# A change to a kernel

A Trainium2 kernel in Tile. Each change is traced through the code before it is run; then its result is given, and at the end why.

## The inputs

From the reference program:

~~~python
kernel_name = 'mk_rec_standalone_d1_rec_4c84f0'
~~~

The reference program's inputs, by name, type and shape:

~~~text
r_history: int32 [16384, 100]
r_target: int32 [16384]
L0_rec_near_pois: int32 [50000, 32]
L0_rec_E_in: float32 [50001, 32]
L0_rec_E_out: float32 [50001, 32]
L0_rec_E_hist: float32 [50001, 64]
L0_rec_E_tgt: float32 [50001, 64]
L0_rec_W1: float32 [128, 128]
L0_rec_b1: float32 [128]
L0_rec_W2: float32 [1, 128]
~~~

## The kernel

This version passes the check below.

~~~python
import math
from contextlib import ExitStack
import concourse.bass as bass
import concourse.tile as tile
from concourse import mybir
from concourse.bass import ds
from concourse.masks import make_identity
from concourse._compat import with_exitstack
F32 = mybir.dt.float32
I32 = mybir.dt.int32
U8 = mybir.dt.uint8
E = mybir.EngineType
AF = mybir.ActivationFunctionType
ALU = mybir.AluOpType
AX = mybir.AxisListType
P = 128
ITEMS = 50001
K = 32
G = 32
DE = 64
D = 128
HID = 128
B = 16384
L = 100
EPS = 1e-8
NSUB = 17
NITER = -(-ITEMS // (P * NSUB))
ROWS = NITER * P * NSUB
UC = B // P
BSUB = 4
LG = 4
NG = L // LG
W = 1 + D
LAG = 3
M = 2
HBUF = 20
@with_exitstack
def kernel_body(
    ctx: ExitStack,
    tc: tile.TileContext,
    history: bass.AP,
    target: bass.AP,
    near: bass.AP,
    egeo: bass.AP,
    ehist: bass.AP,
    etgt: bass.AP,
    w1: bass.AP,
    b1: bass.AP,
    w2: bass.AP,
    out: bass.AP,
):
    nc = tc.nc
    const = ctx.enter_context(tc.tile_pool(name="const", bufs=1))
    dram = ctx.enter_context(tc.tile_pool(name="dram", bufs=1, space=bass.MemoryType.DRAM))
    table = dram.tile([ROWS, W], F32, name="table")
    ttab = dram.tile([ROWS, D], F32, name="ttab")
    ident = const.tile([P, P], F32, name="ident")
    make_identity(nc, ident)
    ones = const.tile([P, P], F32, name="ones")
    nc.vector.memset(ones, 1.0)
    b1_sb = const.tile([HID, 1], F32, name="b1_sb")
    nc.sync.dma_start(b1_sb, b1.rearrange("(h o) -> h o", o=1))
    w2_sb = const.tile([HID, 1], F32, name="w2_sb")
    nc.sync.dma_start(w2_sb, w2.rearrange("o h -> h o"))
    w1_sb = const.tile([HID, D], F32, name="w1_sb")
    nc.sync.dma_start(w1_sb, w1)
    w1T = const.tile([D, HID], F32, name="w1T")
    pick = const.tile([HID, NG, NG], F32, name="pick")
    nc.vector.memset(pick, 0.0)
    for g in range(NG):
        nc.vector.tensor_copy(pick[:, g, g : g + 1], w2_sb)
    with tc.tile_pool(name="wps", bufs=1, space=bass.MemoryType.PSUM) as wps:
        w1_ps = wps.tile([D, HID], F32, name="w1_ps")
        nc.tensor.transpose(w1_ps, w1_sb, ident)
        nc.vector.tensor_copy(w1T, w1_ps)
    scale = 1.0 / math.sqrt(G)
    near_v = near.rearrange("(i p j) k -> i p j k", p=P, j=NSUB)
    egeo_v = egeo.rearrange("(i p j) d -> i p j d", p=P, j=NSUB)
    ehist_v = ehist.rearrange("(i p j) d -> i p j d", p=P, j=NSUB)
    table_v = table.rearrange("(i p j) d -> i p j d", p=P, j=NSUB)
    ttab_v = ttab.rearrange("(i p j) d -> i p j d", p=P, j=NSUB)
    nc.scalar.dma_start(ttab[0 : ITEMS - 1, 0:DE], etgt[0 : ITEMS - 1, :])
    nc.scalar.dma_start(ttab[ITEMS - 1 : ITEMS, 0:DE], etgt[ITEMS - 1 : ITEMS, :])
    with (
        tc.manual_schedule(engines={E.Activation, E.DVE, E.SP}),
        tc.tile_pool(name="n_in", bufs=2) as n_in,
        tc.tile_pool(name="n_v", bufs=4) as n_v,
        tc.tile_pool(name="n_p", bufs=1) as n_p,
        tc.tile_pool(name="n_s", bufs=3) as n_s,
        tc.tile_pool(name="n_ps", bufs=2, space=bass.MemoryType.PSUM) as n_ps,
    ):
        its = {}
        subs = {}
        def load(it):
            nidx = n_in.tile([P, NSUB, K], I32, name="nidx")
            nc.sync.dma_start(nidx, near_v[it])
            own = n_in.tile([P, NSUB, 2 * G], F32, name="own")
            nc.sync.dma_start(own, egeo_v[it])
            row = n_in.tile([P, NSUB, W + G], F32, name="row")
            nc.sync.dma_start(row[:, :, 1 : 1 + DE], ehist_v[it])
            its[it] = (nidx, own, row)
        def gather(b):
            v = n_v.tile([P, M, K, 2, G], F32, name="v")
            subs[b]["v"] = v
            for m, s in enumerate(subs[b]["tiles"]):
                it, j = divmod(s, NSUB)
                if j == NSUB // 2 and it + 1 < NITER:
                    load(it + 1)
                nidx = its[it][0]
                for k in range(K):
                    nc.gpsimd.indirect_dma_start(
                        out=v[:, m, k].rearrange("p t d -> p (t d)"),
                        out_offset=None,
                        in_=egeo,
                        in_offset=bass.IndirectOffsetOnAxis(ap=nidx[:, j, k : k + 1], axis=0),
                    )
        def products(b):
            n = len(subs[b]["tiles"])
            v = subs[b]["v"][:, 0:n]
            own_ps = n_ps.tile([P, M, 1, 2 * G], F32, name="own_ps")
            for m, s in enumerate(subs[b]["tiles"]):
                it, j = divmod(s, NSUB)
                nc.scalar.copy(own_ps[:, m, 0, :], its[it][1][:, j, :])
            prod = n_p.tile([P, M, K, 2, G], F32, name="prod")
            nc.vector.tensor_tensor(
                prod[:, 0:n].rearrange("p m k t d -> p m k (t d)"),
                v.rearrange("p m k t d -> p m k (t d)"),
                own_ps[:, 0:n].to_broadcast([P, n, K, 2 * G]),
                ALU.mult,
            )
            sc = n_s.tile([P, M, 2, K], F32, name="sc")
            nc.vector.tensor_reduce(
                sc[:, 0:n].rearrange("p m t k -> p m k t"), prod[:, 0:n], AX.X, ALU.add
            )
            top = n_s.tile([P, M, 2], F32, name="top")
            nc.vector.tensor_reduce(top[:, 0:n], sc[:, 0:n], AX.X, ALU.max)
            nc.vector.tensor_scalar(top[:, 0:n], top[:, 0:n], -scale, None, ALU.mult)
            ex = n_ps.tile([P, M, 2, K], F32, name="ex")
            tot = n_s.tile([P, M, 2, 1], F32, name="tot")
            for m in range(n):
                for t in range(2):
                    nc.scalar.activation(
                        ex[:, m, t, :],
                        sc[:, m, t, :],
                        AF.Exp,
                        bias=top[:, m, t : t + 1],
                        scale=scale,
                        accum_out=tot[:, m, t, :],
                    )
            subs[b]["ex"] = (ex, tot)
        def attended(b):
            n = len(subs[b]["tiles"])
            ex, tot = subs[b]["ex"]
            wv = n_p.tile([P, M, 2, G, K], F32, name="wv")
            for m in range(n):
                for t in range(2):
                    nc.vector.tensor_tensor(
                        wv[:, m, t].rearrange("p d k -> p k d"),
                        subs[b]["v"][:, m, :, t, :],
                        ex[:, m, t, :].rearrange("p (k o) -> p k o", o=1).to_broadcast([P, K, G]),
                        ALU.mult,
                    )
            nc.vector.reciprocal(tot[:, 0:n], tot[:, 0:n])
            att = n_s.tile([P, M, 2, G], F32, name="att")
            nc.vector.tensor_reduce(att[:, 0:n], wv[:, 0:n], AX.X, ALU.add)
            for m, s in enumerate(subs[b]["tiles"]):
                it, j = divmod(s, NSUB)
                nc.vector.tensor_tensor(
                    its[it][2][:, j, 1 + DE : W].rearrange("p (t d) -> p t d", t=2),
                    att[:, m],
                    tot[:, m].to_broadcast([P, 2, G]),
                    ALU.mult,
                )
        def finish(b):
            for s in subs.pop(b)["tiles"]:
                it, j = divmod(s, NSUB)
                row = its[it][2]
                if j == NSUB - 1 or (it == NITER - 1 and j == NSUB - 2):
                    j0 = NSUB - 1 if it == NITER - 1 and j == NSUB - 1 else 0
                    js = slice(j0, j + 1)
                    nc.scalar.copy(row[:, js, W : W + G], row[:, js, 1 + DE : 1 + DE + G])
                    nc.vector.tensor_reduce(row[:, js, 0], row[:, js, 1:W], AX.X, ALU.add)
                    nc.scalar.dma_start(
                        ttab_v[it][:, js, DE:D], row[:, js, 1 + DE + G : W + G]
                    )
                    nc.scalar.dma_start(table_v[it][:, js, :], row[:, js, 0:W])
                if j == NSUB - 1:
                    del its[it]
        NT = NITER * NSUB
        batches = [range(s, min(s + M, NT)) for s in range(0, NT, M)]
        load(0)
        for b in range(len(batches) + 3):
            if b < len(batches):
                subs[b] = {"tiles": batches[b]}
                gather(b)
            if 0 <= b - 2 < len(batches):
                attended(b - 2)
            if 0 <= b - 1 < len(batches):
                products(b - 1)
            if 0 <= b - 3:
                finish(b - 3)
    num = const.tile([P, UC], F32, name="num")
    den = const.tile([P, UC], F32, name="den")
    tsum = const.tile([P, UC], F32, name="tsum")
    tsq = const.tile([P, UC], F32, name="tsq")
    hist_v = history.rearrange("(p i j) l -> i p j l", p=P, j=BSUB)
    tidx = const.tile([P, UC], I32, name="tidx")
    nc.scalar.dma_start(tidx, target.rearrange("(p c) -> p c", p=P))
    tidf = const.tile([P, UC], F32, name="tidf")
    nc.vector.tensor_copy(tidf, tidx)
    with (
        tc.manual_schedule(engines={E.PE, E.Activation, E.DVE, E.SP, E.Pool}),
        tc.tile_pool(name="u_in", bufs=4) as u_in,
        tc.tile_pool(name="u_t", bufs=3) as u_t,
        tc.tile_pool(name="u_h", bufs=HBUF) as u_h,
        tc.tile_pool(name="u_x", bufs=6) as u_x,
        tc.tile_pool(name="u_z", bufs=6) as u_z,
        tc.tile_pool(name="u_s", bufs=3) as u_s,
        tc.tile_pool(name="ps_t", bufs=3, space=bass.MemoryType.PSUM) as ps_t,
        tc.tile_pool(name="ps_z", bufs=3, space=bass.MemoryType.PSUM) as ps_z,
        tc.tile_pool(name="ps_s", bufs=2, space=bass.MemoryType.PSUM) as ps_s,
    ):
        users, hists = {}, {}
        rows, hT, xT, z = {}, {}, {}, {}
        def history_of(i):
            hists[i] = u_in.tile([P, BSUB, L], I32, name="hidx")
            nc.sync.dma_start(hists[i], hist_v[i])
        def target_rows(c):
            t = u_t.tile([P, D], F32, name="t")
            nc.gpsimd.indirect_dma_start(
                out=t,
                out_offset=None,
                in_=ttab[0:ITEMS, :],
                in_offset=bass.IndirectOffsetOnAxis(ap=tidx[:, c : c + 1], axis=0),
            )
            users[c] = {"t": t, "hidx": hists[c // BSUB][:, c % BSUB, :]}
        def target_work(c):
            u = users[c]
            t = u["t"]
            tT_ps = ps_t.tile([P, LG, P], F32, name="hT_ps")
            nc.tensor.transpose(tT_ps[:, 0, :], t, ident)
            tT = u_t.tile([D, 1, P], F32, name="tT")
            nc.vector.tensor_copy(tT[:, 0, :], tT_ps[:, 0, :])
            u["tT"] = tT
            nc.vector.tensor_reduce(tsum[:, c : c + 1], t, AX.X, ALU.add)
            junk = u_t.tile([P, D], F32, name="junk")
            nc.scalar.activation(junk, t, AF.Square, accum_out=tsq[:, c : c + 1])
            keep = u_s.tile([P, L], F32, name="keep")
            idf = u_s.tile([P, L], F32, name="idf")
            nc.vector.tensor_copy(idf, u["hidx"])
            nc.vector.tensor_scalar(keep, idf, 0.0, None, ALU.not_equal)
            nc.vector.scalar_tensor_tensor(
                keep, idf, tidf[:, c : c + 1], keep, ALU.not_equal, ALU.mult
            )
            u["keep"] = keep
            u["hsum"] = u_s.tile([P, L], F32, name="hsum")
        def gather(s):
            c, g = divmod(s, NG)
            rows[s] = u_h.tile([P, LG, W], F32, name="h")
            for q in range(LG):
                l = g * LG + q
                nc.gpsimd.indirect_dma_start(
                    out=rows[s][:, q, :],
                    out_offset=None,
                    in_=table,
                    in_offset=bass.IndirectOffsetOnAxis(
                        ap=users[c]["hidx"][:, l : l + 1], axis=0
                    ),
                )
        def turn(s):
            c, g = divmod(s, NG)
            hT[s] = ps_t.tile([P, LG, P], F32, name="hT_ps")
            for q in range(LG):
                nc.tensor.transpose(hT[s][:, q, :], rows[s][:, q, 1:W], ident)
        def times_target(s):
            c, g = divmod(s, NG)
            xT[s] = u_x.tile([D, LG, P], F32, name="xT")
            nc.vector.tensor_tensor(
                xT[s], hT.pop(s), users[c]["tT"].to_broadcast([D, LG, P]), ALU.mult
            )
        def sums(s):
            c, g = divmod(s, NG)
            nc.vector.tensor_copy(
                users[c]["hsum"][:, g * LG : (g + 1) * LG],
                rows.pop(s)[:, :, 0:1].rearrange("p q o -> p (q o)"),
            )
        def hidden(s):
            z_ps = ps_z.tile([HID, LG, P], F32, name="z_ps")
            nc.tensor.matmul(z_ps, w1T, xT.pop(s), start=True, stop=True)
            z[s] = u_z.tile([HID, LG, P], F32, name="z")
            nc.scalar.activation(z[s], z_ps, AF.Relu, bias=b1_sb)
        def scored(s):
            c, g = divmod(s, NG)
            if g == 0:
                users[c]["bank"] = ps_s.tile([NG, LG, P], F32, name="bank")
            nc.tensor.matmul(
                users[c]["bank"], pick[:, g, :], z.pop(s), start=g == 0, stop=g == NG - 1
            )
        def weights(c):
            flat = u_t.tile([NG, LG, P], F32, name="flat")
            nc.scalar.copy(flat, users[c].pop("bank"))
            users[c]["flat"] = flat
        def exponents(c):
            flat = users[c].pop("flat")
            score = ps_t.tile([P, LG, P], F32, name="hT_ps")
            for q in range(LG):
                nc.tensor.transpose(score[:, q, 0:NG], flat[:, q, :], ident[0:NG, 0:NG])
            users[c]["ea"] = u_s.tile([P, L], F32, name="ea")
            nc.scalar.activation(
                users[c]["ea"].rearrange("p (g q) -> p q g", q=LG), score[:, :, 0:NG], AF.Exp
            )
        def ended(c):
            u = users.pop(c)
            ea = u["ea"]
            nc.vector.tensor_tensor(ea, ea, u["keep"], ALU.mult)
            nc.vector.tensor_reduce(den[:, c : c + 1], ea, AX.X, ALU.add)
            nc.vector.tensor_tensor(ea, ea, u["hsum"], ALU.mult)
            nc.vector.tensor_reduce(num[:, c : c + 1], ea, AX.X, ALU.add)
        last = UC * NG
        history_of(0)
        history_of(1)
        target_rows(0)
        target_work(0)
        for s in range(last + 2 * LAG + 6):
            c, g = divmod(s, NG)
            if s < last:
                if g == 0 and c % BSUB == 2 and 0 < c // BSUB and c // BSUB + 1 < UC // BSUB:
                    history_of(c // BSUB + 1)
                if g == 5 and c + 1 < UC:
                    target_rows(c + 1)
                gather(s)
                turn(s)
                sums(s)
                times_target(s)
            if 0 <= s - LAG < last:
                hidden(s - LAG)
            if 0 <= s - 2 * LAG < last:
                scored(s - 2 * LAG)
            if s < last and g == 15 and c + 1 < UC:
                target_work(c + 1)
            done, left = divmod(s - 2 * LAG - NG, NG)
            if 0 <= done < UC and left == 0:
                weights(done)
            if 0 <= done < UC and left == 1:
                exponents(done)
            if 0 <= done < UC and left == 4:
                ended(done)
    with (
        tc.tile_pool(name="f_s", bufs=1) as f_s,
        tc.tile_pool(name="f_p", bufs=1, space=bass.MemoryType.PSUM) as f_p,
    ):
        root = f_s.tile([P, UC], F32, name="root")
        nc.scalar.activation(root, den, AF.Sqrt)
        part = f_s.tile([P, UC], F32, name="part")
        nc.vector.reciprocal(root, root)
        nc.vector.tensor_tensor(part, num, root, ALU.mult)
        psum1 = f_s.tile([P, 1], F32, name="psum1")
        nc.vector.tensor_reduce(psum1, part, AX.X, ALU.add)
        s_ps = f_p.tile([P, 1], F32, name="s_ps")
        nc.tensor.matmul(s_ps, ones, psum1, start=True, stop=True)
        s = f_s.tile([P, 1], F32, name="s")
        nc.vector.tensor_copy(s, s_ps)
        n1 = f_s.tile([P, 1], F32, name="n1")
        nc.vector.tensor_tensor(n1, s, s, ALU.mult)
        nc.vector.tensor_scalar(n1, n1, float(D), EPS * EPS, ALU.mult, ALU.max)
        nc.scalar.activation(n1, n1, AF.Sqrt)
        n2 = f_s.tile([P, UC], F32, name="n2")
        nc.vector.tensor_scalar(n2, tsq, EPS * EPS, None, ALU.max)
        nc.scalar.activation(n2, n2, AF.Sqrt)
        nc.vector.tensor_scalar(n2, n2, n1, None, ALU.mult)
        pred = f_s.tile([P, UC], F32, name="pred")
        nc.vector.tensor_scalar(pred, tsum, s, None, ALU.mult)
        nc.vector.reciprocal(n2, n2)
        nc.vector.tensor_tensor(pred, pred, n2, ALU.mult)
        res = f_s.tile([P, UC], F32, name="res")
        nc.scalar.activation(res, pred, AF.Sigmoid)
        nc.sync.dma_start(out.rearrange("(p c) -> p c", p=P), res)
def kernel(
    r_history,
    r_target,
    L0_rec_near_pois,
    L0_rec_E_in,
    L0_rec_E_out,
    L0_rec_E_hist,
    L0_rec_E_tgt,
    L0_rec_W1,
    L0_rec_b1,
    L0_rec_W2,
):
    import numpy as _np
    import concourse.bacc as _bacc
    import concourse.tile as _tile
    from concourse import mybir as _mybir
    from concourse.bass_utils import run_bass_kernel_spmd as _run
    near = _np.asarray(L0_rec_near_pois)
    pad = _np.full((ROWS - near.shape[0], K), ITEMS - 1, dtype=near.dtype)
    egeo = _np.zeros((ROWS, 2 * G), dtype=_np.asarray(L0_rec_E_in).dtype)
    egeo[:ITEMS, :G] = L0_rec_E_in
    egeo[:ITEMS, G:] = L0_rec_E_out
    ehist = _np.zeros((ROWS, DE), dtype=_np.asarray(L0_rec_E_hist).dtype)
    ehist[:ITEMS] = L0_rec_E_hist
    given = {
        "history": r_history,
        "target": r_target,
        "near": _np.concatenate([near, pad], axis=0),
        "egeo": egeo,
        "ehist": ehist,
        "etgt": L0_rec_E_tgt,
        "w1": L0_rec_W1,
        "b1": L0_rec_b1,
        "w2": L0_rec_W2,
    }
    nc = _bacc.Bacc("TRN2", target_bir_lowering=False, num_devices=1)
    arrays, args = {}, []
    for name, a in given.items():
        a = _np.ascontiguousarray(a)
        arrays[f"in_{name}_dram"] = a
        args.append(
            nc.dram_tensor(
                f"in_{name}_dram", a.shape, _mybir.dt.from_np(a.dtype), kind="ExternalInput"
            ).ap()
        )
    args.append(nc.dram_tensor("out_0_dram", (B,), F32, kind="ExternalOutput").ap())
    with _tile.TileContext(nc) as tc:
        kernel_body(tc, *args)
    r = _run(nc, [arrays], core_ids=[0])
    return r.results[0]["out_0_dram"]
~~~

## The check

Each version is built for the chip and then run in the instruction-level simulator with its race detector on. The run must end, and the outputs must be finite and agree with the reference within bounds. A version can fail by a data race, a semaphore race, a deadlock, NaN or inf, wrong values, a read of memory that it has not written, or a refusal by the build. The simulator fills memory that was never written with NaN and refuses most reads of bytes that still belong to an earlier tile. Tile gives a tile its slot at its first write; tiles of one tag take their slots in the order in which the code first writes them, while other ready work may be reordered; a deadlock over slots is found when the kernel is built.

## Change 1, to the kernel above

~~~diff
--- before.py
+++ after.py
@@ -8,7 +8,7 @@
 from concourse._compat import with_exitstack
 F32 = mybir.dt.float32
 I32 = mybir.dt.int32
-U8 = mybir.dt.uint8
+U16 = mybir.dt.uint16
 E = mybir.EngineType
 AF = mybir.ActivationFunctionType
 ALU = mybir.AluOpType
@@ -30,8 +30,8 @@
 BSUB = 4
 LG = 4
 NG = L // LG
-W = 1 + D
-LAG = 3
+W = D + 1
+LS = 4
 M = 2
 HBUF = 20
 @with_exitstack
@@ -96,9 +96,10 @@
             nc.sync.dma_start(nidx, near_v[it])
             own = n_in.tile([P, NSUB, 2 * G], F32, name="own")
             nc.sync.dma_start(own, egeo_v[it])
-            row = n_in.tile([P, NSUB, W + G], F32, name="row")
-            nc.sync.dma_start(row[:, :, 1 : 1 + DE], ehist_v[it])
-            its[it] = (nidx, own, row)
+            row = n_in.tile([P, NSUB, D + G], F32, name="row")
+            nc.sync.dma_start(row[:, :, 0:DE], ehist_v[it])
+            half = n_in.tile([P, NSUB, W], F32, name="half")
+            its[it] = (nidx, own, row, half)
         def gather(b):
             v = n_v.tile([P, M, K, 2, G], F32, name="v")
             subs[b]["v"] = v
@@ -166,7 +167,7 @@
             for m, s in enumerate(subs[b]["tiles"]):
                 it, j = divmod(s, NSUB)
                 nc.vector.tensor_tensor(
-                    its[it][2][:, j, 1 + DE : W].rearrange("p (t d) -> p t d", t=2),
+                    its[it][2][:, j, DE:D].rearrange("p (t d) -> p t d", t=2),
                     att[:, m],
                     tot[:, m].to_broadcast([P, 2, G]),
                     ALU.mult,
@@ -174,16 +175,21 @@
         def finish(b):
             for s in subs.pop(b)["tiles"]:
                 it, j = divmod(s, NSUB)
-                row = its[it][2]
+                row, half = its[it][2:]
                 if j == NSUB - 1 or (it == NITER - 1 and j == NSUB - 2):
                     j0 = NSUB - 1 if it == NITER - 1 and j == NSUB - 1 else 0
                     js = slice(j0, j + 1)
-                    nc.scalar.copy(row[:, js, W : W + G], row[:, js, 1 + DE : 1 + DE + G])
-                    nc.vector.tensor_reduce(row[:, js, 0], row[:, js, 1:W], AX.X, ALU.add)
-                    nc.scalar.dma_start(
-                        ttab_v[it][:, js, DE:D], row[:, js, 1 + DE + G : W + G]
-                    )
-                    nc.scalar.dma_start(table_v[it][:, js, :], row[:, js, 0:W])
+                    nc.scalar.copy(row[:, js, D : D + G], row[:, js, DE : DE + G])
+                    nc.vector.tensor_reduce(half[:, js, D], row[:, js, 0:D], AX.X, ALU.add)
+                    for b2 in range(2):
+                        nc.vector.tensor_copy(
+                            half[:, js, b2 * DE : b2 * DE + DE].bitcast(U16),
+                            row[:, js, 0:D].bitcast(U16).rearrange(
+                                "p j (d b) -> p j b d", b=2
+                            )[:, :, b2, :],
+                        )
+                    nc.scalar.dma_start(ttab_v[it][:, js, DE:D], row[:, js, DE + G : D + G])
+                    nc.scalar.dma_start(table_v[it][:, js, :], half[:, js, :])
                 if j == NSUB - 1:
                     del its[it]
         NT = NITER * NSUB
@@ -213,15 +219,16 @@
         tc.tile_pool(name="u_in", bufs=4) as u_in,
         tc.tile_pool(name="u_t", bufs=3) as u_t,
         tc.tile_pool(name="u_h", bufs=HBUF) as u_h,
-        tc.tile_pool(name="u_x", bufs=6) as u_x,
+        tc.tile_pool(name="u_b", bufs=4) as u_b,
+        tc.tile_pool(name="u_x", bufs=8) as u_x,
         tc.tile_pool(name="u_z", bufs=6) as u_z,
         tc.tile_pool(name="u_s", bufs=3) as u_s,
-        tc.tile_pool(name="ps_t", bufs=3, space=bass.MemoryType.PSUM) as ps_t,
-        tc.tile_pool(name="ps_z", bufs=3, space=bass.MemoryType.PSUM) as ps_z,
+        tc.tile_pool(name="ps_t", bufs=1, space=bass.MemoryType.PSUM) as ps_t,
+        tc.tile_pool(name="ps_z", bufs=5, space=bass.MemoryType.PSUM) as ps_z,
         tc.tile_pool(name="ps_s", bufs=2, space=bass.MemoryType.PSUM) as ps_s,
     ):
         users, hists = {}, {}
-        rows, hT, xT, z = {}, {}, {}, {}
+        rows, halves, xT, z = {}, {}, {}, {}
         def history_of(i):
             hists[i] = u_in.tile([P, BSUB, L], I32, name="hidx")
             nc.sync.dma_start(hists[i], hist_v[i])
@@ -268,21 +275,26 @@
                     ),
                 )
         def turn(s):
-            c, g = divmod(s, NG)
-            hT[s] = ps_t.tile([P, LG, P], F32, name="hT_ps")
+            halves[s] = u_b.tile([P, LG, 2, P], U16, name="hb")
             for q in range(LG):
-                nc.tensor.transpose(hT[s][:, q, :], rows[s][:, q, 1:W], ident)
-        def times_target(s):
-            c, g = divmod(s, NG)
-            xT[s] = u_x.tile([D, LG, P], F32, name="xT")
-            nc.vector.tensor_tensor(
-                xT[s], hT.pop(s), users[c]["tT"].to_broadcast([D, LG, P]), ALU.mult
-            )
+                nc.sync.dma_start_transpose(
+                    out=halves[s][:, q], in_=rows[s][:, q, 0:D].bitcast(U16)
+                )
         def sums(s):
             c, g = divmod(s, NG)
             nc.vector.tensor_copy(
                 users[c]["hsum"][:, g * LG : (g + 1) * LG],
-                rows.pop(s)[:, :, 0:1].rearrange("p q o -> p (q o)"),
+                rows.pop(s)[:, :, D : D + 1].rearrange("p q o -> p (q o)"),
+            )
+        def times_target(s):
+            c, g = divmod(s, NG)
+            xT[s] = u_x.tile([D, LG, P], F32, name="xT")
+            nc.vector.tensor_copy(
+                xT[s].bitcast(U16).rearrange("p q (u b) -> p q u b", b=2),
+                halves.pop(s).rearrange("p q b u -> p q u b"),
+            )
+            nc.vector.tensor_tensor(
+                xT[s], xT[s], users[c]["tT"].to_broadcast([D, LG, P]), ALU.mult
             )
         def hidden(s):
             z_ps = ps_z.tile([HID, LG, P], F32, name="z_ps")
@@ -321,7 +333,7 @@
         history_of(1)
         target_rows(0)
         target_work(0)
-        for s in range(last + 2 * LAG + 6):
+        for s in range(last + LS + 6):
             c, g = divmod(s, NG)
             if s < last:
                 if g == 0 and c % BSUB == 2 and 0 < c // BSUB and c // BSUB + 1 < UC // BSUB:
@@ -332,13 +344,12 @@
                 turn(s)
                 sums(s)
                 times_target(s)
-            if 0 <= s - LAG < last:
-                hidden(s - LAG)
-            if 0 <= s - 2 * LAG < last:
-                scored(s - 2 * LAG)
+                hidden(s)
+            if 0 <= s - LS < last:
+                scored(s - LS)
             if s < last and g == 15 and c + 1 < UC:
                 target_work(c + 1)
-            done, left = divmod(s - 2 * LAG - NG, NG)
+            done, left = divmod(s - LS - NG, NG)
             if 0 <= done < UC and left == 0:
                 weights(done)
             if 0 <= done < UC and left == 1:
~~~

### Trace

1. The hunks in order.
- `U8` becomes `U16`.
- `W = D + 1` is still 129. `LAG` goes and `LS = 4` comes.
- `load`: `row` is [P,17,160] with `ehist` at 0:64. A new tag `half` [P,17,129] joins `n_in` (bufs 2).
- `attended` writes `row[:, j, 64:128]`.
- `finish`: the sum goes to `half[:, js, 128]`, two U16 copies split low and high halves, and `table` is stored from `half`.
- Pools: new `u_b` (4), `u_x` 8, `ps_t` 1, `ps_z` 5.
- `turn` becomes DMA transposes on the sync queue into `hb` [P,4,2,128] U16.
- `sums` reads column 128. `times_target` re-interleaves the halves and multiplies in place.
- The loop runs `hidden(s)` at once, `scored` at lag 4, and the tail is shortened.

2. Is every byte of `row` written before it is read? Columns 0:64 come from the DMA, 64:128 from `attended`, and 128:160 from `nc.scalar.copy(row[:, js, D : D + G], row[:, js, DE : DE + G])`. The `ttab` store reads 96:160, which is the second attention half followed by the first. The old slice 97:161 held the same thing shifted by one, so `ttab` is unchanged.

3. Is `half` filled correctly? `row[:, js, 0:D].bitcast(U16)` has 256 elements per j. With `(d b)` and b=2, `[:, :, b2, :]` takes 128 elements at step 2.
- For b2=0 the destination is F32 columns 0:64, which are U16 elements 0:128, the low halves.
- For b2=1 it is columns 64:128, U16 elements 128:256, the high halves.
- Column 128 is written by the reduce. All 129 columns are written for `js`.
- The vector engine computes in fp32 and is exact below 2^24, so values up to 65535 survive the copy.
- Offsets are multiples of 2 bytes, which meets the alignment rule.

For it=22 the first store covers j=0..15 and the second j=16. Both write their `half` part before the DMA reads it.

4. Slots for `half`. Tile `half` of it is first written in `finish` at the end of it and released by the `table` DMA on the scalar queue. The tile of it+2 is first written about 17 batches later, so two slots suffice.

5. First-phase SBUF per partition, in bytes.
- `n_in`: nidx 2176, own 4352, row 10880, half 8772, total 26180, doubled 52360.
- `n_v`: 16384×4 = 65536.
- `n_p`: 32768.
- `n_s`: about 3200.
- `const`: pick 2500, four 512-byte tiles, six [P,128] tiles at most, under 8000.

The total is about 162 KB against roughly 208 KiB usable, so it fits with a wide margin.

6. Float bit patterns in `table`. Columns 0:64 now hold pairs of low halves, and some of these read as NaN when viewed as F32. About 1 word in 256 has an all-ones exponent. These words move by the `table` DMA and the indirect gather into `h`, both F32 to F32 with no cast, so the bits pass unchanged. No engine reads them as F32: `turn` bitcasts to U16 and `sums` reads only column 128. Whether the simulator objects to NaN patterns carried by an F32 DMA is not shown by the printed lines. This stays an open risk and is not a finding.

7. The new transpose: is it legal? The Trainium skill page "DMA: Bandwidth & Descriptors" requires the following.
- It must be issued from SP or ACT: `nc.sync` is SP.
- The destination must be SBUF: `u_b` is SBUF.
- The dtype must be 2-byte. The page names bf16 and fp16, and U16 has that width.
- The partition count must be a multiple of 16: it is 128.
- The SBUF address must be 32-byte aligned.

8. Alignment by hand.
- Destination `halves[s][:, q]` starts at q×2×128×2 = 0, 512, 1024, 1536 bytes, all multiples of 32.
- Source `rows[s][:, q, 0:D]` starts at q×129×4 = 0, 516, 1032, 1548 bytes. Modulo 32 these are 0, 4, 8, 12.
- Moving the sum to column D aligns only q=0. The source is also in SBUF, and three of every four transposes start off a 32-byte boundary.

The page's row says "SBUF alignment" without naming a side. If it covers both sides, `turn(0)` breaks the rule at q=1. If it covers only the destination, the line is legal. The printed code shows the misalignment but not the builder's test.

9. Layout, supposing the transpose is accepted. The input is [128 users, 256] and the output is [128, 2, 128].
- The code needs `hb[d, q, b, u] = in[u, b*128 + d]`, that is, each 128-column block transposed into slot b.
- Under that reading, `times_target` writes `xT` U16 element (q, u, b) from `hb[:, q, b, u]`. This rebuilds low then high half, giving the F32 value h[u,d] on partition d.
- The other reading, source column 2d+b, would scramble the values.

The Trainium skill does not say which mapping a three-dimensional output gets. The shape matches the first reading.

10. Concurrent transposes. All transposes come from one queue, SP, so they form one stream. The gathers on Pool are plain. `history_of` shares the SP queue, and its slots (4) are freed by gathers that do not wait on later SP work.

11. PSUM banks: `ps_t` 1, `ps_z` 5 and `ps_s` 2 total 8. Does a single `hT_ps` slot deadlock? The tag now serves only `tT_ps` and `score`.
- `target_work(c+1)` runs at g=15, and its DVE copy follows directly and frees the slot.
- `exponents(done)` runs at s = 29 + 25·done + 1, so s=30 (g=5) for done=0, and the Exp frees the slot.
- The two uses alternate ten or more steps apart.

12. Loop timing.
- `scored(24)` runs at s=28 and `weights(0)` at s=29. `scored(25)` opens the second bank at s=29, and the third is needed at s=54, after bank 0 was freed.
- `z` tiles live from s to s+4, five at once against 6 slots. `z(s)` needs `scored(s-6)`, which sits earlier on PE.
- `ended(0)` is at s=33. `keep` tiles for users 0 and 1 are live then, and user 2's comes at s=40, within 3 slots.
- Last trip: last=3200 and the range ends at 3209. For done=127, `weights` is at 3204, `exponents` at 3205 and `ended` at 3208, so all run.
- `rows.pop(s)` in `sums` follows `turn`, and `halves.pop` and `xT.pop` follow their writes.

13. Removed instructions. The PE transposes and their PSUM reads go. The dependencies gather → transpose → copy → multiply → matmul all run through pool tiles that Tile tracks, including the in-place multiply on DVE.

14. Weighing. Slots, banks, coverage and loop bounds all close. The one printed departure from a stated rule is the transpose source at byte offsets 516, 1032 and 1548. It occurs on every trip and would be met at build time, before any NaN pattern from step 6 or layout error from step 9 could show. The forecast is a refusal of the `dma_start_transpose` operand. A pass remains possible if the alignment binds only the destination.

Verdict before the run: the build refuses it (chance of passing: 40 in 100).

### Result

The version produced NaN or inf.

~~~text
NonfiniteError: half_135 has 551 nan elements, 0.19629217966256268%
~~~

## Trying a fix

Step 6 names this fault: low-half pairs read as F32. The message's percentage gives 128×17×129 elements in `half_135`; 128×17×64 pairs at 1 in 256 predict 544 NaNs, near 551. Integer `half`, `table` and `h` must carry them, with only the sum viewed as F32.

~~~diff
--- before.py
+++ after.py
@@ -53,5 +53,5 @@
     const = ctx.enter_context(tc.tile_pool(name="const", bufs=1))
     dram = ctx.enter_context(tc.tile_pool(name="dram", bufs=1, space=bass.MemoryType.DRAM))
-    table = dram.tile([ROWS, W], F32, name="table")
+    table = dram.tile([ROWS, W], I32, name="table")
     ttab = dram.tile([ROWS, D], F32, name="ttab")
     ident = const.tile([P, P], F32, name="ident")
@@ -99,5 +99,5 @@
             row = n_in.tile([P, NSUB, D + G], F32, name="row")
             nc.sync.dma_start(row[:, :, 0:DE], ehist_v[it])
-            half = n_in.tile([P, NSUB, W], F32, name="half")
+            half = n_in.tile([P, NSUB, W], I32, name="half")
             its[it] = (nidx, own, row, half)
         def gather(b):
@@ -181,5 +181,7 @@
                     js = slice(j0, j + 1)
                     nc.scalar.copy(row[:, js, D : D + G], row[:, js, DE : DE + G])
-                    nc.vector.tensor_reduce(half[:, js, D], row[:, js, 0:D], AX.X, ALU.add)
+                    nc.vector.tensor_reduce(
+                        half.bitcast(F32)[:, js, D], row[:, js, 0:D], AX.X, ALU.add
+                    )
                     for b2 in range(2):
                         nc.vector.tensor_copy(
@@ -264,5 +266,5 @@
         def gather(s):
             c, g = divmod(s, NG)
-            rows[s] = u_h.tile([P, LG, W], F32, name="h")
+            rows[s] = u_h.tile([P, LG, W], I32, name="h")
             for q in range(LG):
                 l = g * LG + q
@@ -285,5 +287,5 @@
             nc.vector.tensor_copy(
                 users[c]["hsum"][:, g * LG : (g + 1) * LG],
-                rows.pop(s)[:, :, D : D + 1].rearrange("p q o -> p (q o)"),
+                rows.pop(s).bitcast(F32)[:, :, D : D + 1].rearrange("p q o -> p (q o)"),
             )
         def times_target(s):
~~~

The store and the gathers now move I32 to I32, so the packed halves are never examined as floats, while the reduce and `sums` still use a real F32 sum in column 128. Sizes and slots stay the same. The remaining risk lies in the second phase, which the NaN may have hidden: the layout of the three-dimensional transpose output and its slots. A pass is more likely than not. Chance of passing: 72 in 100.

The patched version passed the check.

The run confirms that integer typing of `half`, `table` and `h` satisfies the check, and that in the simulator the second phase with its transposes ends with values within bounds; it was not run on a chip. The patch only quiets the check: the same bytes move through the same instructions, now typed I32. It keeps the whole change and adds no ordering. No run separates the three declarations, so it is not proven that each is needed.

## Why change 1 failed

The deciding rule comes from the message: the simulator rejects NaN patterns in a DMA's source read through an F32 view, even though the data is only moved. The reader is likely `nc.scalar.dma_start(table_v[it][:, js, :], half[:, js, :])`, the only F32 read of the tile; the message names no instruction. Before the change this store read real floats from `row`.

The Trainium skill page "DMA: Bandwidth & Descriptors" describes an ordinary DMA as a memory copy that casts only when the dtypes differ or the destination is float32r, so these F32 to F32 patterns pass unchanged.

On a chip. Only the checker objects to this; by the code and the pages no harm to the result on a chip follows (not run).

The trace in hindsight. Step 6 found the words and their rate, then set them aside: "This stays an open risk and is not a finding." It judged the F32 `table` DMA by whether the bits pass unchanged, although the check lists NaN or inf as a failure. Multiplying its rate by the words of one full store would have shown hundreds of NaN patterns, on any schedule and from the first phase on.

Step 14 ranked the transpose source offsets 516, 1032 and 1548 first and said that they "would be met at build time". That assumed a builder test which step 8 itself called unseen. The build accepted them, and the patched version keeps `rows[s][:, q, 0:D].bitcast(U16)` at the same offsets. Whether the chip tolerates that source alignment is not run.

The block mapping supposed in step 9 holds in the simulator for the patched version. The counts in steps 4, 5, 11 and 12 recount correctly.

To carry over. When a change packs 16-bit halves of floats into a tile through `bitcast`, check the dtype of the view through which each instruction and each DMA reads them; it is the declared dtype only where the read takes no `bitcast`. Low halves viewed as F32 form a NaN about once in 256 words, and the simulator rejects them where a DMA reads them through that view.
